# A change to a kernel

A Trainium2 kernel in raw Bass for eight cores. Each change is traced through the code before it is run; then its result is given, and at the end why.

## The inputs

From the reference program:

~~~python
kernel_name = 'mk_conv_seq_d2_conv_nhwc256_r4_4aea4e'
~~~

The reference program's inputs, by name, type and shape, before any split over the cores:

~~~text
x: float32 [32, 56, 56, 64]
L0_conv_kernel: float32 [3, 3, 64]
L1_conv_afno_w1: float32 [2, 16, 4, 32]
L1_conv_afno_b1: float32 [2, 16, 32]
L1_conv_afno_w2: float32 [2, 16, 32, 4]
L1_conv_afno_b2: float32 [2, 16, 4]
L1_conv_wq: float32 [64, 64]
L1_conv_bq: float32 [64]
L1_conv_wk: float32 [64, 64]
L1_conv_bk: float32 [64]
L1_conv_wv: float32 [64, 64]
L1_conv_bv: float32 [64]
L1_conv_lnk_g: float32 [8, 8]
L1_conv_lnk_b: float32 [8, 8]
L1_conv_lnv_g: float32 [8, 8]
L1_conv_lnv_b: float32 [8, 8]
L1_conv_wo: float32 [64, 64]
L1_conv_bo: float32 [64]
L1_conv_w_up: float32 [512, 64]
L1_conv_b_up: float32 [512]
L1_conv_w_down: float32 [64, 512]
L1_conv_b_down: float32 [64]
L1_conv_n1_g: float32 [64]
L1_conv_n1_b: float32 [64]
L1_conv_n2_g: float32 [64]
L1_conv_n2_b: float32 [64]
L1_conv_n3_g: float32 [64]
L1_conv_n3_b: float32 [64]
~~~

## The kernel

This version passes the check below. Parts that the changes do not touch are left out, as marked.

~~~python
from contextlib import ExitStack
import numpy as np
import concourse.bass as bass
import concourse.mybir as mybir
F32 = mybir.dt.float32
I32 = mybir.dt.int32
ALU = mybir.AluOpType
ACT = mybir.ActivationFunctionType
AX_X = mybir.AxisListType.X
B, H, W, C = 32, 56, 56, 64
CORES = 8
BC = B // CORES
PAIRS = BC // 2
TOK = H * W
KW = W // 2 + 1
FREQ = KW * H
NB, EXP, HEADS = 16, 8, 8
BS, DH = C // NB, C // HEADS
# ... lines 19 to 22 left out
P = 128
BANK = 512
T2 = 2 * W
NT = H // 2
CH = 8 * W
NCH = TOK // CH
QUARTERS = [(0, 7), (7, 7), (14, 7), (21, 8)]
ZT_ORDER = (0, 2, 1, 3, 4, 5, 6, 7)
KW_JOBS = [j for k, n in QUARTERS for j in ((k, 4), (k + 4, n - 4))]
assert sum(n for _, n in QUARTERS) == KW
STEPS = [(n, b) for n in range(len(QUARTERS)) for b in range(2)]
HC = 2 * NB * HID // P
ROW_TILES = P // 32
CHUNK_OF = [2 * (j % ROW_TILES) + j // ROW_TILES for j in range(HC)]
# ... lines 37 to 51 stand in the diff
UP_FIRST = [1, 2, 3, 4, 5, 6, 1, 2] + [3, 4, 5, 1, 2, 3, 4, 5]
def whole_chunks(final):
    return range(2, NCH if final else LN1_FROM)
def up_banks(final):
# ... lines 56 to 68 stand in the diff
NEXT_TAPS = (0, 2, 2, 2, 2, 0, 0)
ZW = KW * 2
DW = 2 * ZW
KP = (KW + 1) // 2
HS = 64
TAPS = [(dy, dx) for dy in range(3) for dx in range(3) if (dy, dx) != (1, 1)]
def constants():
    def angle(a, b, n):
        return 2 * np.pi * ((np.outer(a, b)) % n) / n
    k_w, k_h, pos = np.arange(KW), np.arange(H), np.arange(W)
    eye2 = np.eye(2)
    a = angle(pos, k_w, W)
    one = np.stack([np.cos(a), -np.sin(a)], -1) / np.sqrt(W)
# ... lines 82 to 96 left out
    one = np.stack([twice * np.cos(a), -twice * sin], 1) / np.sqrt(W)
# ... lines 98 to 102 left out
    def sum_to_first(n):
        rest, first = np.eye(n), np.zeros((n, n))
# ... lines 105 to 108 left out
    out = dict(
        k_dft_w=dft_w, k_dft_h=dft_h, k_idft_re=idft_h[0], k_idft_im=idft_h[1], k_idft_w=idft_w,
        k_centre=centre, k_centre_head=np.eye(P) - same_head / DH,
# ... lines 112 to 154 left out
    w_up, w_down = np.asarray(w["L1_conv_w_up"]), np.asarray(w["L1_conv_w_down"])
# ... lines 156 to 171 left out
        at, parts = 0, []
# ... lines 173 to 180 left out
def build(nc, x, out, groups, places):
    ctx = ExitStack()
    with ctx:
        def sb(name, shape, dt=F32):
            return ctx.enter_context(nc.sbuf_tensor(name, shape, dt))
        stored = ctx.enter_context(nc.semaphore("stored"))
        sems = []
        def sem(name):
            s = ctx.enter_context(nc.semaphore(name))
            sems.append(s)
            return s
        big = sb("big", [P, 2 * 2 * UC * CH])
        used = groups["prep"].shape[1]
        group_sb = {"first": sb("first_w", list(groups["first"].shape)),
                    "second": sb("second_w", list(groups["second"].shape)), "kept": sb("kept_w", list(groups["kept"].shape)),
                    "prep": big[:, 0:used]}
        wt = {n: group_sb[group][0:shape[0], at:at + shape[1]] for n, (group, at, shape) in places.items()}
# ... lines 198 to 212 left out
        xin = sb("xin", [P, TOK])
        x1 = sb("x1", [P, TOK])
        c1 = sb("c1", [P, NT * P])
# ... lines 216 to 219 left out
        tk_tile = tk[:, :].rearrange("p (t c) -> p t c", c=P)
# ... lines 221 to 239 left out
        vw = sx[:, 0:2 * FREQ].rearrange("p (h k r) -> p h k r", h=H, r=2)
        sq = sb("sq", [P, 2, BANK])
        over = sq
        ln_sum, ln_std, ln_rstd = (sb("ln_" + n, [P, NT * 2]) for n in ("sum", "std", "rstd"))
        kv_sum, kv_std = (sb("kv_" + n, [P, 2, BANK // DH]) for n in ("sum", "std"))
        tap_p = sb("tap_p", [P, (NCH - NEXT_DVE) * CH])
        kv_rstd = sb("kv_rstd", [P, 4, BANK // DH])
        eps, gelu_ready = sb("eps", [P, 1]), sb("gelu_ready", [P, 1])
        ln_half, ln_prod = sb("ln_half", [P, NT * 2]), sb("ln_prod", [P, NT * 2])
        kv_masked, kvt = sb("kv_masked", [P, P]), sb("kvt", [P, P])
# ... lines 250 to 257 stand in the diff
            "w_mm", "w_act", "w_sel", "w_fold_mm", "fold_out"))
        ln1_mm, ln1_sq, ln1_sum, ln1_std, ln1_rstd, x_norm, dw_mm, dw_out, x_kept, w_cols_out = (sem(n) for n in (
            "ln1_mm", "ln1_sq", "ln1_sum", "ln1_std", "ln1_rstd", "x_norm", "dw_mm", "dw_out", "x_kept", "w_cols_out"))
        x_in, next_done, next_tap, next_pool = (sem(n) for n in (
            "x_in", "next_done", "next_tap", "next_pool"))
        next_mm, next_out, next_sq, next_sum, next_std, next_rstd, next_norm, next_dw_mm, next_dw_out = (sem(n) for n in (
            "next_mm", "next_out", "next_sq", "next_sum", "next_std", "next_rstd", "next_norm", "next_dw_mm", "next_dw_out"))
        zt_mm, dh_mm, over_out, over_last, below_out, spec_out, spec_last, st_mm, ih_mm, v_out = (sem(n) for n in (
            "zt_mm", "dh_mm", "over_out", "over_last", "below_out", "spec_out", "spec_last", "st_mm", "ih_mm", "v_out"))
        vt_mm, iw_mm, x2_out, ln2_sq, ln2_sum, ln2_std, ln2_rstd, ln2_out, x3_mm, x3_out, ones_out = (sem(n) for n in (
            "vt_mm", "iw_mm", "x2_out", "ln2_sq", "ln2_sum", "ln2_std", "ln2_rstd", "ln2_out", "x3_mm", "x3_out", "ones_out"))
        x4_mm, ln3_sq, ln3_sum, ln3_out, ut_mm, down_mm, res_out, o_out = (sem(n) for n in (
            "x4_mm", "ln3_sq", "ln3_sum", "ln3_out", "ut_mm", "down_mm", "res_out", "o_out"))
        kv_mm, kc_out, kv_sqd, kv_summed, kv_stdd, kv_rstdd, k_hat, kv_acc = (sem(n) for n in (
            "kv_mm", "kc_out", "kv_sqd", "kv_summed", "kv_stdd", "kv_rstdd", "k_hat", "kv_acc"))
        dc_in, zw_ready, kvt_ready, kv_chain, t1_mm, t1_out, mix_mm, mix_ready = (sem(n) for n in (
            "dc_in", "zw_ready", "kvt_ready", "kv_chain", "t1_mm", "t1_out", "mix_mm", "mix_ready"))
        m_in = [[sem(f"m_in{n}_{b}") for b in range(2)] for n in range(len(QUARTERS))]
        def bank(b, n, parts=P):
            return ps[0:parts, b, 0:n]
        def quarter(n):
            k, m = QUARTERS[n]
            return slice(k * H, (k + m) * H)
        def st_pairs(g):
            return range(2 * g, min(2 * g + 2, KP))
        def moved(b, ri, cols):
            return f_mov[ri:P:2, b, cols], f_sb[b * C:(b + 1) * C, ri * FREQ + cols.start:ri * FREQ + cols.stop]
# ... lines 285 to 291 stand in the diff
                              src[:, :, :, 1:], by.broadcast_to([T2, 2, P // DH, DH - 1]), ALU.mult)\
               .then_inc(done, 1)
        def head_tiles(t, which):
            src = kc[0:T2, t % 6, :].rearrange("p (s v h d) -> p s v h d", s=2, v=2, d=DH)[:, :, which]
            by = kv_rstd[0:T2, t % 4, :].rearrange("p (s v h) -> p s v h", s=2, v=2)[:, :, which]
            return src, by.unsqueeze(3)
        def pair_rows(k):
            return HS + H if 2 * k + 1 < KW else H
        def inverse_banks(part):
# ... lines 301 to 303 left out
        def st_copy(k):
            rows, o = pair_rows(k), (k % 2) * 2 * P
            dst = tk_part[0:rows, k, :, :].rearrange("p r (g c) -> p g r c", c=16)
            src = ps[0:rows, ST_BANKS[k // 2], o:o + 2 * P].rearrange("p (g r c) -> p g r c", r=2, c=16)
            return dst, src
        def wait_shared(eng, even, odd, job):
            if job % 2 == 0:
                eng.wait_ge(even, job // 2 + 1)
            else:
                eng.wait_ge(odd, job // 2 + 1)
        def tap_area(t, row, n):
            dy, dx = TAPS[t]
            r0, r1 = max(row, 1 - dy), min(row + n, H + 1 - dy)
            c0, c1 = max(0, 1 - dx), min(W, W + 1 - dx)
            rows = xin[:, :].rearrange("p (h w) -> p h w", w=W)
            return (r0, r1, c0, c1), rows[:, r0 + dy - 1:r1 + dy - 1, c0 + dx - 1:c1 + dx - 1]
# ... lines 320 to 333 left out
        def conv_tap(dve, conv, i, row, n, done):
            to, before, src = tap_regions(conv, i, row, n)
            dve.scalar_tensor_tensor(to, src, tap_weight(i, row), before, ALU.mult, ALU.add).then_inc(done, 1)
# ... lines 337 to 339 left out
        def deviations(act, first, last, done):
            at = slice(first * 8, last * 8)
            act.activation(ln_std[0:T2, at], ln_sum[0:T2, at], ACT.Sqrt, bias=eps[0:T2, :]).then_inc(done, 1)
# ... lines 343 to 349 stand in the diff
        PREP_BANK, FOLD_BANK = 7, 4
        KV_BIASES = 7
        def conv_place(r):
            return parts[:, r * CH:(r + 1) * CH]
        def first_sync(sp):
            sp.dma_start(group_sb["first"][:, :], groups["first"]).then_inc(first_in, 16)
            for row, n, arrived in X_PARTS:
                at = slice(row * W, (row + n) * W)
                sp.dma_start(xin[:, at], x[0, :, at]).then_inc(arrived, 16)
            sp.dma_start(group_sb["second"][:, :], groups["second"]).then_inc(second_in, 16)
            sp.dma_start(group_sb["prep"][:, :], groups["prep"]).then_inc(prep_in, 16)
            sp.dma_start(group_sb["kept"][:, :], groups["kept"]).then_inc(kept_in, 16)
        def first_gpsimd(pool):
# ... lines 363 to 366 left out
            pool.wait_ge(second_in, 16)
            pool.tensor_tensor(y_b[:, :], col["b_down"], col["n3_b"], ALU.add)
            pool.tensor_scalar(dc_b[:, :], col["n1_b"], float(np.sqrt(W)), None, ALU.mult)
            pool.tensor_scalar(dc_s[:, :], col["n1_b"], float(np.sqrt(TOK)), None, ALU.mult)
            pool.wait_ge(kept_in, 16)
            pool.tensor_scalar(shrink_lo[:, :], wt["b_l2"][:, :], -1.0, -LAM, ALU.mult, ALU.add)
            pool.tensor_scalar(over_b[:, :], wt["b_l2"][:, :], -LAM, None, ALU.add)
            pool.tensor_scalar(plus_b[:, :], wt["b_l2"][:, :], LAM, None, ALU.add)
            for n in ("r_lnk_g", "r_lnk_b"):
# ... lines 376 to 397 stand in the diff
                pe.wait_ge(conv_act, 4)
# ... lines 399 to 409 stand in the diff
                for s in range(4):
                    t = 4 * LN1_ORDER[i] + s
                    mm = pe.matmul(ps[0:T2, LN1_BANKS[i], s * P:(s + 1) * P], x1[:, t * T2:(t + 1) * T2],
                                   wt["k_centre"][:, :], start=True, stop=True)
                mm.then_inc(ln1_mm, 1)
            def rows_dft(i):
                pe.wait_ge(x_norm, i + 1)
                pe.wait_ge(x_kept, i + 1)
                for s in range(4):
                    mm = pe.matmul(ps[:, LN1_BANKS[i], s * DW:(s + 1) * DW], tk_tile[0:T2, 4 * LN1_ORDER[i] + s, :],
                                   wt["k_dft_w"][:, :], start=True, stop=True)
                mm.then_inc(dw_mm, 1)
            def weight_products():
                pe.wait_ge(prep_in, 16)
# ... lines 424 to 428 left out
                for u in range(UC):
                    mm = pe.matmul(ps[:, PREP_BANK, 3 * P + 3 + u:3 * P + 4 + u], wt["w_up"][:, u * P:(u + 1) * P],
                                   wt["w_n3_b0"][:, :], start=True, stop=True)
                mm.then_inc(w_mm, 1)
            def folded_weights():
# ... lines 434 to 439 left out
                pe.matmul(ps[:, FOLD_BANK, 2 * P:3 * P], rest_g[:, :], wt["k_centre"][:, :], start=True, stop=False)
                pe.matmul(ps[:, FOLD_BANK, 2 * P:3 * P], o_sel[:, :], wt["k_centre"][:, :], start=False, stop=True)
                pe.matmul(ps[:, FOLD_BANK, 3 * P:4 * P], v_fix[:, :], wo_c[:, :], start=True, stop=False)
                pe.matmul(ps[:, FOLD_BANK, 3 * P:4 * P], v_first[:, :], wo_c[:, :], start=False, stop=True)
# ... lines 444 to 453 stand in the diff
            weight_products()
            for i in range(7):
                rows_dft(i)
            folded_weights()
        def first_scalar(act):
            act.wait_ge(eps_set, 1)
            act.activation(ln_std[:, 0:1], eps[:, :], ACT.Sqrt)
            def conv_copy(r):
                act.wait_ge(conv_mm, 1)
                act.activation(conv_place(r), bank(r, CH), ACT.Copy).then_inc(conv_act, 1)
# ... lines 464 to 469 left out
            def keep(i):
                g = LN1_ORDER[i]
                act.wait_ge(ln1_mm, i + 1)
                act.activation(c1[0:T2, g * BANK:(g + 1) * BANK], bank(LN1_BANKS[i], BANK, T2), ACT.Copy).then_inc(x_kept, 1)
# ... lines 474 to 482 left out
            def layer1_sign(oi):
                dst, src = (a[:, :].rearrange("p (c o m) -> p c o m", o=2, m=C)[:, :, oi, :] for a in (l1_w, wt["w_l1"]))
# ... lines 485 to 596 left out
        def pair_programs(pair):
# ... lines 598 to 619 left out
            def wait_relu(eng, job):
                step, c = divmod(job, HC)
                on_dve = sum(len(chunks) for chunks in RELU_DVE[:step]) + sum(d <= c for d in RELU_DVE[step])
                if c in RELU_DVE[step]:
                    eng.wait_ge(relu_dve, on_dve)
                else:
                    eng.wait_ge(relu_act, job + 1 - on_dve)
# ... lines 627 to 635 left out
            def ln1_product(pe, x1_next, g):
                if g == 0:
                    pe.wait_ge(next_done, len(TAPS))
                if g < 2:
                    pe.wait_ge(o_out, groups_done + LN1_FROM - 1)
                if g == NEXT_DVE:
                    pe.wait_ge(next_pool, len(TAPS))
                if g >= 2:
                    pe.wait_ge(next_out, g - 1)
                for s in range(4):
                    t = 4 * g + s
                    mm = pe.matmul(ps[0:T2, NEXT_BANKS[g % 2], s * P:(s + 1) * P], x1_next[:, t * T2:(t + 1) * T2],
                                   wt["k_centre"][:, :], start=True, stop=True)
                mm.then_inc(next_mm, 1)
# ... lines 650 to 655 left out
            def ln1_squares_sum(dve, g):
                dve.wait_ge(next_sq, g + 1)
                dve.tensor_copy(c1[0:T2, g * BANK:(g + 1) * BANK], bank(NEXT_BANKS[g % 2], BANK, T2)).then_inc(next_out, 1)
                squares_sum(dve, g, sq[0:T2, g % 2, :], next_sum)
# ... lines 660 to 664 left out
            DW_BANKS = (2, 3, 4, 7, 5)
            def row_transform(pe, g):
# ... lines 667 to 669 left out
                for s in range(4):
                    mm = pe.matmul(ps[:, DW_BANKS[g % 5], s * DW:(s + 1) * DW], tk_tile[0:T2, 4 * g + s, :],
# ... lines 672 to 678 left out
            def pair_sync(sp):
                if not final:
                    sp.wait_ge(conv_mm, 1)
                    sp.wait_ge(conv_done, len(DVE_ROWS) * len(TAPS))
                    sp.dma_start(xin[:, :], x[pair + 1, :, :]).then_inc(x_in, 16)
                for n in range(len(QUARTERS)):
                    sp.wait_ge(f_act, n + 1)
                    sp.wait_ge(f_dve, n + 1)
                    for b in range(2):
                        for ri in range(2):
                            sp.dma_start(*moved(b, ri, quarter(n))).then_inc(m_in[n][b], 16)
                for c, n in STORES:
                    at = slice(c * CH, (c + n) * CH)
                    sp.wait_ge(o_out, groups_done + c + n)
                    sp.dma_start(out[pair, :, at], ostage[:, at]).then_inc(stored, 16)
            def pair_tensor(pe):
                pe.wait_ge(spectrum_copied, NT // 4)
                for g in ZT_ORDER:
                    first, n = KW_JOBS[g]
                    if pair > 0 and g == DOWN_BANKS[False][NCH - 1]:
                        pe.wait_ge(o_out, groups_done)
                    if pair == 0 and g == FOLD_BANK:
                        pe.wait_ge(fold_out, 1)
                    for i, k in enumerate(range(first, first + n)):
                        mm = pe.transpose(ps[0:T2, g, i * P:(i + 1) * P], flat[:, k * T2:(k + 1) * T2], eye[:, :])
# ... lines 704 to 715 stand in the diff
                    if sub == 0:
# ... lines 717 to 728 stand in the diff
                        pe.matmul(bank(l1_bank(step, j), cols), l1_w[rows, sub * P:(sub + 1) * P], f_mov[rows, b, quarter(n)],
                                  start=True, stop=True).then_inc(l1_mm, 1)
                def layer2(step, half):
                    cols = QUARTERS[STEPS[step][0]][1] * H
                    if half == 0 and step < LAST_STEP:
                        wait_relu(pe, (step + 1) * HC)
                    for last in (2, 3):
                        wait_relu(pe, step * HC + half * ROW_TILES + last)
                    for q in range(ROW_TILES):
                        j = half * ROW_TILES + q
                        c = CHUNK_OF[j]
                        mm = pe.matmul(ps[32 * q:32 * q + 32, l2_bank(step), 0:cols],
                                       wt["w_l2"][:, c * 32:(c + 1) * 32], f_hid[:, step % 2, j, 0:cols],
                                       start=(half == 0), stop=(half == 1))
                    if half == 1:
                        mm.then_inc(l2_mm, 1)
                def spectrum_transposes(g):
                    if g < 6:
                        wait_relu(pe, LAST_STEP * HC + 2 + g)
                    last = min(max(2 * k + 1 for k in st_pairs(g)), KW - 1)
# ... lines 749 to 752 left out
                    for k in st_pairs(g):
                        n = pair_rows(k)
                        for b in range(2):
                            o, at = ((k % 2) * 2 + b) * P, (b * KW + 2 * k) * HS
                            mm = pe.transpose(ps[0:n, ST_BANKS[g], o:o + P], sx[:, at:at + n], eye[:, :])
                    mm.then_inc(st_mm, 1)
# ... lines 759 to 764 stand in the diff
                for half in range(2):
                    layer2(LAST_STEP, half)
                for g in range(8):
                    spectrum_transposes(g)
                for part in range(4):
                    wait_shared(pe, st_act, st_dve, 2 * part)
                    wait_shared(pe, st_act, st_dve, 2 * part + 1)
                    last = [ks[-1] for _, ks, _ in inverse_banks(part)]
                    for i in range(4):
                        for ri, name in enumerate(("k_idft_re", "k_idft_im")):
                            for odd in range(2):
                                k = 8 * part + 2 * i + odd
                                if k < KW:
                                    rows = slice(odd * HS, odd * HS + H)
                                    mm = pe.matmul(ps[:, ST_BANKS[2 * part + odd], i * T2:(i + 1) * T2],
                                                   tk_part[rows, k // 2, ri, :], wt[name][rows, :],
                                                   start=(ri == 0), stop=(ri == 1))
                                    if ri == 1 and k in last:
                                        mm.then_inc(ih_mm, 1)
                pe.wait_ge(v_out, steps_done + 8)
                def rows_back(g):
                    for s in range(4):
                        t = 4 * g + s
                        mm = pe.matmul(ps[0:DW, g, s * P:(s + 1) * P], sx[:, t * DW:(t + 1) * DW], wt["k_centre"][:, :],
                                       start=True, stop=True)
                    mm.then_inc(vt_mm, 1)
# ... lines 791 to 797 left out
                def kv(t):
                    held = KV_BANKS[t % len(KV_BANKS)]
                    pe.wait_ge(x3_out, groups_done + max(t // 2 + 1, held + 1 if held < NCH else 0))
                    if t >= len(KV_BANKS):
                        pe.wait_ge(kc_out, jobs_done + t - len(KV_BANKS) + 1)
                    for s in range(2):
                        at = (2 * t + s) * T2
                        mm = pe.matmul(ps[0:T2, held, s * 2 * P:(s + 1) * 2 * P], x3[:, at:at + T2],
                                       kv_w[:, :], start=True, stop=True)
                    mm.then_inc(kv_mm, 1)
# ... lines 808 to 810 left out
                def kv_products(t):
                    if t == 0:
                        pe.wait_ge(x3_out, groups_done + NCH)
                    pe.wait_ge(k_hat, jobs_done + t + 1)
                    wait_values(pe, t)
                    for s in range(2):
                        mm = pe.matmul(bank(6, P + 2), vhat[0:T2, t % 3, s, :], khat[0:T2, t % 3, s, :],
                                       start=(t == 0 and s == 0), stop=(t == KV_JOBS - 1 and s == 1))
                    mm.then_inc(kv_acc, 1)
                for t in range(NT // 4 + 5):
                    if t < NT // 4:
                        rows_back(t)
                    if 2 <= t < NT // 4 + 2:
# ... lines 824 to 829 stand in the diff
                            mm = pe.transpose(ps[:, g, s * T2:(s + 1) * T2], tk_tile[0:T2, 4 * g + s, :],
                                              eye[0:T2, 0:T2])
                        mm.then_inc(x3_mm, 1)
                    if t >= 6:
                        kv(t - 6)
                for t in range(KV_AHEAD, KV_JOBS + KV_LAG):
                    if t < KV_JOBS:
# ... lines 837 to 843 stand in the diff
                pe.matmul(bank(0, P), kvt[:, :], wo_v[:, :], start=True, stop=True).then_inc(t1_mm, 1)
                keep_busy(1)
                pe.wait_ge(t1_out, pair + 1)
                pe.matmul(bank(1, P), wq_g[:, :], t1[:, :], start=True, stop=True).then_inc(mix_mm, 1)
                keep_busy(1)
                def u_transposes(c):
                    pe.wait_ge(ln3_out, groups_done + c + 1)
                    if c >= 1:
                        wait_u(pe, c - 1)
                    for s in range(4):
                        mm = pe.transpose(ps[:, XT_BANK, s * T2:(s + 1) * T2], tk_tile[0:T2, 4 * c + s, :],
                                          eye[0:T2, 0:T2])
                    mm.then_inc(ut_mm, 1)
                pe.wait_ge(mix_ready, pair + 1)
                for g in range(NT // 4):
                    for s in range(4):
                        mm = pe.matmul(ps[0:T2, g, s * P:(s + 1) * P], x3[:, (4 * g + s) * T2:(4 * g + s + 1) * T2], mix[:, :],
                                       start=True, stop=True)
                    mm.then_inc(x4_mm, 1)
                u_transposes(0)
                def up(c, jobs):
                    for j in jobs:
                        job, (u, b) = c * 2 * UC + j, divmod(j, 2)
                        if banks[job] in banks[:job]:
                            pe.wait_ge(gelu_out, last_up(banks[job], job))
                        elif banks[job] < NT // 4:
                            pe.wait_ge(x4_kept, banks[job])
                        if c in whole_chunks(final) and j == 2 * UC - 1:
                            pe.wait_ge(o_out, groups_done + c - 1)
                        elif c == NCH - 1 and banks[job] == 7:
                            pe.wait_ge(o_out, groups_done + 5)
                        if j == 0:
                            wait_u(pe, c)
                        rows = slice(b * C, (b + 1) * C)
                        pe.matmul(bank(banks[job], CH), up_w[rows, u * P:(u + 1) * P], u_sb[rows, c % U_SLOTS, :],
                                  start=True, stop=True).then_inc(up_mm, 1)
                def down(c, u):
                    pe.wait_ge(gelu_out, 2 * UC * c + 2 * u + 2)
                    if u == 0 and down_banks[c] == XT_BANK:
                        wait_u(pe, NCH - 1)
                    elif u == 0:
                        if c >= 1:
                            pe.wait_ge(gelu_out, last_up(down_banks[c], 2 * UC * min(c + 2, NCH)))
                        if c >= 2 and down_banks[c] >= 6:
                            pe.wait_ge(o_out, groups_done + c - 1)
                    for b in range(2):
                        mm = pe.matmul(ps[b * C:(b + 1) * C, down_banks[c], 0:CH],
                                       wt["w_down"][:, u * C:(u + 1) * C], m_hid[:, c % 2, 2 * u + b, :],
                                       start=(u == 0), stop=(u == UC - 1))
                    if u == UC - 1:
                        mm.then_inc(down_mm, 1)
# ... lines 895 to 897 left out
                for half in range(2):
                    for u in (2 * half, 2 * half + 1):
                        down(0, u)
                    up(1, range(4 * half, 4 * half + 4))
                    if half == 0:
                        u_transposes(2)
                for c in whole_chunks(final):
                    up(c, range(2 * UC))
                    if c + 1 < NCH:
                        u_transposes(c + 1)
# ... lines 908 to 927 stand in the diff
                    pe.wait_ge(gelu_out, NCH * 2 * UC)
                    pe.wait_ge(o_out, groups_done + LN1_FROM)
                    for g in range(NT // 4):
                        row_transform(pe, g)
                    down(NCH - 1, UC - 1)
            def pair_scalar(act):
                for g in range(0, 8, 2):
                    first, n = KW_JOBS[g]
                    act.wait_ge(zt_mm, steps_done + ZT_ORDER.index(g) + 1)
                    act.activation(tk_tile[0:T2, first:first + n, :],
                                   bank(g, n * P, T2).rearrange("p (k c) -> p k c", c=P), ACT.Copy).then_inc(zt_act, 1)
                for g in range(0, 8, 2):
# ... lines 940 to 942 left out
                    act.activation(*frequencies(g), ACT.Copy).then_inc(f_act, 1)
# ... lines 944 to 952 left out
                def above(step):
                    n, b = STEPS[step]
                    first, count = QUARTERS[n]
# ... lines 956 to 999 left out
                for t in range(NT // 4 + 2):
# ... lines 1001 to 1004 left out
                    if t < NT // 4:
                        act.wait_ge(x2_out, groups_done + t + 1)
                        if t >= 2:
                            act.wait_ge(ln2_sum, groups_done + t - 1)
                        act.activation(sq[0:T2, t % 2, :], bank(t, BANK, T2), ACT.Square, scale=C ** -0.5).then_inc(ln2_sq, 1)
                    if 1 <= t <= NT // 4:
                        act.wait_ge(ln2_sum, groups_done + t)
                        deviations(act, t - 1, t, ln2_std)
                    if t >= 2:
                        g = t - 2
                        act.wait_ge(x3_mm, groups_done + g + 1)
                        act.activation(x3[:, g * CH:(g + 1) * CH], bank(g, CH), ACT.Copy).then_inc(x3_out, 1)
# ... lines 1017 to 1025 left out
                def ln3_square(g):
                    act.wait_ge(x4_mm, groups_done + g + 1)
                    act.activation(x4_sq[0:T2, g, :], bank(g, BANK, T2), ACT.Square, scale=C ** -0.5).then_inc(ln3_sq, 1)
                def x4_copy(g):
                    act.activation(tk[0:T2, g * BANK:(g + 1) * BANK], bank(g, BANK, T2), ACT.Copy).then_inc(x4_kept, 1)
                def u_copy(c):
                    act.wait_ge(ut_mm, groups_done + c + 1)
                    wait_u_slot(act, c)
# ... lines 1034 to 1042 stand in the diff
                    if c == 1:
                        act.wait_ge(ln3_sum, groups_done + NT // 4)
                    if c >= 2:
                        act.wait_ge(down_mm, groups_done + c - 1)
                    for j in range(2 * UC):
                        job = c * 2 * UC + j
# ... lines 1049 to 1056 stand in the diff
                    deviations(act, 0, NT // 4, next_std)
                    for g in range(NT // 4):
                        row_transform_copy(act, g)
            def pair_vector(dve):
                if pair == 0:
                    dve.wait_ge(cols_out, 1)
                for g in range(1, 8, 2):
                    first, n = KW_JOBS[g]
                    dve.wait_ge(zt_mm, steps_done + ZT_ORDER.index(g) + 1)
                    dve.tensor_copy(tk_tile[0:T2, first:first + n, :],
# ... lines 1067 to 1075 stand in the diff
                    cols = QUARTERS[STEPS[step][0]][1] * H
                    wait_hid_slot(dve, step)
                    for c in range(HC):
                        if c in RELU_DVE[step]:
                            job = step * HC + c
                            dve.wait_ge(l1_mm, job + 1)
                            dve.tensor_scalar(f_hid[:, step % 2, c, 0:cols], bank(l1_bank(step, c), cols),
                                              wt["b_l1"][:, CHUNK_OF[c]:CHUNK_OF[c] + 1], 0.0, ALU.add, ALU.max)\
                               .then_inc(relu_dve, 1)
                def band(step):
                    n, b = STEPS[step]
                    first, count = QUARTERS[n]
# ... lines 1088 to 1090 left out
                    dve.tensor_scalar(over[:, step % 2, 0:count * H].rearrange("p (k h) -> p k h", h=H),
                                      spec[:, b, first:first + count, 0:H], 0.0, 2 * LAM, ALU.max, ALU.min).then_inc(over_out, 1)
                def shrink_last():
                    n, b = STEPS[LAST_STEP]
                    first, count = QUARTERS[n]
                    src, above = (a.rearrange("p (k h) -> p k h", h=H) for a in (
                        bank(l2_bank(LAST_STEP), count * H), over[:, LAST_STEP % 2, 0:count * H]))
                    dve.wait_ge(over_last, pair + 1)
                    dve.scalar_tensor_tensor(spec[:, b, first:first + count, 0:H], src, shrink_lo[:, :], above,
                                             ALU.subtract, ALU.min).then_inc(spec_last, 1)
                def spectrum_copies(g):
                    dve.wait_ge(st_mm, steps_done + g + 1)
                    for k in st_pairs(g):
                        cp = dve.tensor_copy(*st_copy(k))
# ... lines 1105 to 1110 stand in the diff
                spectrum_copies(1)
                for g in range(3, 8, 2):
                    spectrum_copies(g)
                dve.wait_ge(zw_ready, pair + 1)
                for part in range(4):
                    for i, (_, ks, held) in enumerate(inverse_banks(part)):
                        at = slice(ks[0], ks[-1] + 1, 2)
                        rows = vw[:, :, at, :].rearrange("p h k r -> p k h r")
                        dve.wait_ge(ih_mm, steps_done + 2 * part + i + 1)
                        dve.tensor_tensor(rows, bank(held, len(ks) * T2).rearrange("p (k h r) -> p k h r", h=H, r=2),
                                          zw[:, at, :, :], ALU.add).then_inc(v_out, 1)
                def rows_copy(g):
                    dve.wait_ge(vt_mm, groups_done + g + 1)
# ... lines 1124 to 1187 left out
                def ln3_inverses(batch):
                    first, last = LN3_BATCHES[batch]
                    at = slice(first * 8, last * 8)
                    half, y, prod = (a[0:T2, at] for a in (ln_half, ln_rstd, ln_prod))
# ... lines 1192 to 1206 left out
                def ln3_norm(g):
# ... lines 1208 to 1211 left out
                    dve.tensor_tensor(
                        to, to if g >= 1 else bank(g, BANK, T2).rearrange("p (n c) -> p n c", c=C),
                        ln_rstd[0:T2, g * 8:(g + 1) * 8].unsqueeze(2).broadcast_to([T2, 8, C]), ALU.mult)\
                       .then_inc(ln3_out, 1)
                def u_copy(c):
                    dve.wait_ge(ut_mm, groups_done + c + 1)
                    wait_u_slot(dve, c)
                    dve.tensor_copy(u_sb[:, c % U_SLOTS, :], bank(XT_BANK, CH)).then_inc(u_dve, 1)
                def output(c):
                    at = slice(c * CH, (c + 1) * CH)
                    dve.wait_ge(down_mm, groups_done + c + 1)
                    dve.wait_ge(res_out, groups_done + c + 1)
                    dve.tensor_tensor(ostage[:, at], bank(down_banks[c], CH), ostage[:, at], ALU.add).then_inc(o_out, 1)
# ... lines 1225 to 1235 left out
                taps_done = 0
                for c in range(NCH):
                    if U_ACT < c + 1 < NCH and (final or c not in whole_chunks(final)):
# ... lines 1239 to 1244 stand in the diff
                                dve.wait_ge(next_done, t)
                            conv_tap(dve, x1, t, 0, 8 * NEXT_DVE, next_done)
# ... lines 1247 to 1260 stand in the diff
                    dve.wait_ge(next_rstd, 1)
                    for g in range(NT // 4):
                        ln1_norm(dve, g)
                output(NCH - 1)
            def pair_gpsimd(pool):
                def next_taps(taps):
                    rows = (8 * NEXT_DVE, H - 8 * NEXT_DVE)
                    for t in taps:
                        to, before, src = tap_regions(x1, t, *rows)
# ... lines 1270 to 1272 left out
                        pool.tensor_scalar(product, src, tap_weight(t, rows[0]), None, ALU.mult).then_inc(next_tap, 1)
# ... lines 1274 to 1279 left out
                for step in range(LAST_STEP):
                    n, b = STEPS[step]
                    first, count = QUARTERS[n]
                    part = spec[:, b, first:first + count, 0:H]
# ... lines 1284 to 1292 left out
                for t in range(KV_JOBS):
# ... lines 1294 to 1297 left out
                    src, by = head_tiles(t, 0)
# ... lines 1299 to 1302 left out
                def residual(c):
                    if c == 0 and pair > 0:
                        pool.wait_ge(stored, 16 * len(STORES) * pair)
# ... lines 1306 to 1308 left out
                for c in range(NCH):
                    residual(c)
            return pair_sync, pair_tensor, pair_scalar, pair_vector, pair_gpsimd
        programs = [pair_programs(pair) for pair in range(PAIRS)]
        all_sems = range(sems[0].num, sems[-1].num + 1)
        assert len(all_sems) == len(sems)
        with nc.Block() as block:
            @block.sync
            def _(sp):
# ... lines 1318 to 1324 stand in the diff
                for _, pair_tensor, _, _, _ in programs:
                    pair_tensor(pe)
            @block.scalar
            def _(act):
                first_scalar(act)
                for _, _, pair_scalar, _, _ in programs:
                    pair_scalar(act)
            @block.vector
            def _(dve):
                first_vector(dve)
                for _, _, _, pair_vector, _ in programs:
                    pair_vector(dve)
            @block.gpsimd
            def _(pool):
                first_gpsimd(pool)
# ... lines 1340 to 1345 stand in the diff
    nc = _bacc.Bacc("TRN2", target_bir_lowering=False, num_devices=CORES)
    images = np.asarray(inputs["x"]).reshape(CORES, PAIRS, 2, TOK, C).transpose(0, 1, 2, 4, 3)
    images = np.ascontiguousarray(images).reshape(CORES, PAIRS, P, TOK)
    joined, places = packed({**constants(), **laid_out(inputs)})
    x = nc.dram_tensor("in_x_dram", (PAIRS, P, TOK), F32, kind="ExternalInput").ap()
    groups = {n: nc.dram_tensor(f"in_{n}_dram", a.shape, F32, kind="ExternalInput").ap() for n, a in joined.items()}
    out = nc.dram_tensor("out_0_dram", (PAIRS, P, TOK), F32, kind="ExternalOutput").ap()
# ... lines 1353 to 1357 left out
~~~

## The check

Each version is built for the chip and then run in the instruction-level simulator with its race detector on. The run must end, and the outputs must be finite and agree with the reference within bounds. A version can fail by a data race, a semaphore race, a deadlock, NaN or inf, wrong values, a read of memory that it has not written, or a refusal by the build. The simulator fills memory that was never written with NaN and refuses most reads of bytes that still belong to an earlier tile.

## Change 1, to the kernel above

~~~diff
--- before.py
+++ after.py
@@ -37,15 +37,19 @@
 LAST_STEP = len(STEPS) - 1
 def l1_bank(step, j):
     return (step + j) % 8
+LATE = 7
+def dh_bank(g):
+    return l1_bank(0, 0) if g == LATE else g
 def l2_bank(step):
     return l1_bank(step + 1, 0)
 ST_BANKS = [l1_bank(LAST_STEP, j) for j in range(2, HC)] + [l2_bank(LAST_STEP - 1), l2_bank(LAST_STEP)]
 POOL_TAPS_FIRST = 5
 UC = FF // P
 KV_JOBS = NT // 2
-KV_AHEAD, KV_LAG = 6, 6
+KV_AHEAD, KV_LAG, KV_FILL = 6, 6, 3
 KV_BANKS = (7, 0, 1, 2, 3, 4, 5)
 VT_DVE = (1, 3)
+WAITED = {4: 2, 5: 2, 6: 1}
 LN1_FROM = NCH - 2
 XT_BANK = 0
 DOWN_BANKS = {False: (7, 6, 7, 6, 7, 0, 1), True: (7, 6, 7, 6, 7, 6, 7)}
@@ -56,13 +60,17 @@
     down, banks = DOWN_BANKS[final], list(UP_FIRST)
     for c in whole_chunks(final):
         banks += [down[c - 1]] + [1 + (6 * (c - 2) + i) % 5 for i in range(6)] + [down[c]]
-    return banks if final else banks + [4, 1, 2, 3, 4, 1, 2, 3] + [4, 1, 2, 3, 4, 7, 2, 3]
+    return banks if final else banks + 2 * [7, 1, 2, 3, 4, 7, 1, 2]
 UP_BANKS = {final: up_banks(final) for final in (False, True)}
 U_SLOTS = 3
 U_ACT = 1
 LN3_BATCHES = ((0, 2), (2, 7))
 NEWTON_STEPS = 3
 NEXT_BANKS = (5, 6)
+NEXT_GROUPS = {LN1_FROM: ((0, 1), (), (), (2, 3)), LN1_FROM + 1: ((4, 5), (6,), (), ())}
+NEXT_FIRST = {LN1_FROM: 2, LN1_FROM + 1: 3}
+def next_groups(c):
+    return [g for part in NEXT_GROUPS[c] for g in part]
 NEXT_DVE = NCH - 2
 STORES = ((0, 3), (3, 2), (5, 1), (6, 1))
 VALUES_DVE = tuple(range(3, KV_JOBS, 3)) + (KV_JOBS - 1,)
@@ -250,8 +258,8 @@
         t1 = sb("t1", [P, P])
         mix = sb("mix", [P, P])
         ps = ctx.enter_context(nc.psum_tensor("ps", [P, 8, BANK], F32))
-        first_in, second_in, mid_in, top_in, low_in, prep_in, kept_in = (sem(n) for n in (
-            "first_in", "second_in", "mid_in", "top_in", "low_in", "prep_in", "kept_in"))
+        first_in, second_in, lanes_free, mid_in, half_in, top_in, low_in, prep_in, kept_in = (sem(n) for n in (
+            "first_in", "second_in", "lanes_free", "mid_in", "half_in", "top_in", "low_in", "prep_in", "kept_in"))
         diag_out, conv_mm, conv_act, conv_done, eps_set, cols_out = (sem(n) for n in (
             "diag_out", "conv_mm", "conv_act", "conv_done", "eps_set", "cols_out"))
         w_mm, w_act, w_sel, w_fold_mm, fold_out = (sem(n) for n in (
@@ -285,7 +293,7 @@
         def frequencies(g):
             first, n = KW_JOBS[g]
             return (f_sb.rearrange("p (r k h) -> p k r h", r=2, h=H)[:, first:first + n],
-                    bank(g, n * T2).rearrange("p (k r h) -> p k r h", r=2, h=H))
+                    bank(dh_bank(g), n * T2).rearrange("p (k r h) -> p k r h", r=2, h=H))
         def norm_values(eng, t, done):
             src, by = head_tiles(t, 1)
             eng.tensor_tensor(vhat[0:T2, t % 3, :, :].rearrange("p s (h d) -> p s h d", d=DH)[:, :, :, 1:],
@@ -343,7 +351,7 @@
         def inverses(dve, first, last, done):
             at = slice(first * 8, last * 8)
             dve.reciprocal(ln_rstd[0:T2, at], ln_std[0:T2, at]).then_inc(done, 1)
-        X_PARTS = ((47, 9, low_in), (15, 32, mid_in), (0, 15, top_in))
+        X_PARTS = ((47, 9, low_in), (15, 18, mid_in), (33, 14, half_in), (0, 15, top_in))
         DVE_ROWS = ((48, 8), (0, 16))
         PE_BLOCK = 2
         LN1_ORDER, LN1_BANKS = (6, 0, 1, 2, 3, 4, 5), (4, 5, 6, 0, 1, 2, 3)
@@ -376,22 +384,22 @@
                 last = pool.tensor_tensor(wt[n][:, :], wt[n][:, :], wt["k_head_mask"][:, :], ALU.mult)
             last.then_inc(cols_out, 1)
         def first_tensor(pe):
-            def conv_taps(which):
+            def conv_taps(half, which):
                 for t in which:
                     for c in range(4):
-                        row = 8 * (PE_BLOCK + c)
+                        row = 8 * PE_BLOCK + 16 * half + 4 * c
                         if t < 0:
-                            area = (row, row + 8, 0, W)
-                            src = xin[:, :].rearrange("p (h w) -> p h w", w=W)[:, row:row + 8, :]
+                            area = (row, row + 4, 0, W)
+                            src = xin[:, :].rearrange("p (h w) -> p h w", w=W)[:, row:row + 4, :]
                         else:
-                            area, src = tap_area(t, row, 8)
-                        r0, r1, c0, c1 = (area[0] - row, area[1] - row, area[2], area[3])
+                            area, src = tap_area(t, row, 4)
+                        r0, r1, c0, c1 = (area[0] - row + 4 * half, area[1] - row + 4 * half, area[2], area[3])
                         for r in range(4):
                             lanes = slice(32 * r, 32 * r + 32)
                             to = ps[32 * c:32 * c + 32, r, 0:CH].rearrange("p (h w) -> p h w", w=W)[:, r0:r1, c0:c1]
                             mm = pe.matmul(to, diag[lanes, (t + 1) * 32:(t + 2) * 32], src[lanes],
                                            start=(t < 0), stop=(t == len(TAPS) - 1))
-                if t == len(TAPS) - 1:
+                if half == 1 and t == len(TAPS) - 1:
                     mm.then_inc(conv_mm, 1)
             def centre_tiled():
                 pe.wait_ge(prep_in, 16)
@@ -399,11 +407,17 @@
                 for s in range(4):
                     for r in range(4):
                         for c in range(4):
-                            lanes = slice(32 * c, 32 * c + 32)
-                            mm = pe.matmul(ps[0:T2, c, s * P:(s + 1) * P], conv_place(r)[lanes, s * T2:(s + 1) * T2],
+                            tile = (s + 2 * (c // 2)) % 4
+                            half, row = divmod(8 * c + 2 * tile, 16)
+                            lanes = slice(32 * (row // 4), 32 * (row // 4) + 32)
+                            at = (2 * half + row % 4 // 2) * T2
+                            mm = pe.matmul(ps[0:T2, c, tile * P:(tile + 1) * P], conv_place(r)[lanes, at:at + T2],
                                            wt["k_centre4"][lanes, r * P:(r + 1) * P], start=(r == 0), stop=(r == 3))
                             if s == r == 3:
                                 mm.then_inc(ln1_mm, 1)
+                    if s == 1:
+                        mm.then_inc(lanes_free, 1)
+                        pe.wait_ge(lanes_free, 1)
             def centre(i):
                 pe.wait_ge(second_in, 16)
                 pe.wait_ge(conv_done, len(TAPS) * (1 if LN1_ORDER[i] == 6 else 2))
@@ -444,10 +458,12 @@
                 pe.matmul(ps[:, PREP_BANK, 0:P], wt["w_wqT"][:, :], rest_g[:, :], start=True, stop=True).then_inc(w_fold_mm, 1)
             pe.wait_ge(diag_out, 1)
             pe.wait_ge(mid_in, 16)
+            conv_taps(0, range(-1, len(TAPS)))
+            pe.wait_ge(half_in, 16)
             pe.wait_ge(low_in, 16)
-            conv_taps(range(-1, 5))
+            conv_taps(1, range(-1, 2))
             centre(0)
-            conv_taps(range(5, len(TAPS)))
+            conv_taps(1, range(2, len(TAPS)))
             centre(1)
             centre(2)
             centre_tiled()
@@ -704,12 +720,15 @@
                     mm.then_inc(zt_mm, 1)
                 if pair == 0:
                     pe.wait_ge(kept_in, 16)
-                for g, (first, n) in enumerate(KW_JOBS):
+                def column_transform(g):
+                    first, n = KW_JOBS[g]
                     wait_shared(pe, zt_act, zt_dve, g)
                     for i, k in enumerate(range(first, first + n)):
-                        mm = pe.matmul(ps[:, g, i * T2:(i + 1) * T2], tk_tile[0:T2, k, :],
+                        mm = pe.matmul(ps[:, dh_bank(g), i * T2:(i + 1) * T2], tk_tile[0:T2, k, :],
                                        wt["k_dft_h"][:, :], start=True, stop=True)
                     mm.then_inc(dh_mm, 1)
+                for g in range(LATE):
+                    column_transform(g)
                 def layer1(step, sub):
                     n, b = STEPS[step]
                     cols = QUARTERS[n][1] * H
@@ -717,12 +736,14 @@
                         pe.wait_ge(m_in[n][b], 32 * (pair + 1))
                     for g in range(ROW_TILES):
                         j = sub * ROW_TILES + g
-                        if step == 0:
+                        if step == 0 and j == LATE:
+                            wait_shared(pe, zt_act, zt_dve, LATE)
+                        elif step == 0:
                             wait_shared(pe, f_act, f_dve, j)
                         elif j < HC - 1:
                             wait_relu(pe, (step - 1) * HC + j + 1)
                         elif step == 1:
-                            wait_relu(pe, 0)
+                            wait_shared(pe, f_act, f_dve, LATE)
                         else:
                             pe.wait_ge(below_out, shrunk + step - 1)
                         rows = slice(32 * g, 32 * g + 32)
@@ -759,6 +780,9 @@
                 for step in range(len(STEPS)):
                     for sub in range(2):
                         layer1(step, sub)
+                    if step == 0:
+                        wait_relu(pe, 0)
+                        column_transform(LATE)
                     if step >= 1:
                         for half in range(2):
                             layer2(step - 1, half)
@@ -824,6 +848,11 @@
                         image_rows(t - 2)
                     if t >= 5:
                         g = t - 5
+                        if g in WAITED:
+                            held = KV_BANKS[g - 1]
+                            pe.wait_ge(x3_out, groups_done + held + 1)
+                            for _ in range(WAITED[g]):
+                                pe.matmul(bank(held, 2 * P), wt["k_centre"][:, :], wt["w_down"][:, 0:2 * P], start=True, stop=True)
                         pe.wait_ge(ln2_out, groups_done + g + 1)
                         pe.wait_ge(ones_out, groups_done + g + 1)
                         for s in range(4):
@@ -837,7 +866,7 @@
                         kv(t)
                     if t >= KV_LAG:
                         kv_products(t - KV_LAG)
-                    if t >= KV_JOBS:
+                    if KV_JOBS <= t < KV_JOBS + KV_FILL:
                         keep_busy(1)
                 keep_busy(1)
                 pe.wait_ge(kvt_ready, pair + 1)
@@ -908,20 +937,20 @@
                     for u in range(UC):
                         down(c - 1, u)
                 for c in range(whole_chunks(final)[-1] + 1, NCH):
-                    for half in range(2):
-                        us = (2 * half, 2 * half + 1)
-                        for u in us:
-                            up(c, (2 * u, 2 * u + 1))
-                        if half == 0 and c + 1 < NCH:
-                            u_transposes(c + 1)
-                        if (c, half) == (LN1_FROM, 0) and not final:
-                            pe.wait_ge(ln3_out, groups_done + NT // 4)
-                        for u in us:
-                            if (c - LN1_FROM) * UC + u in range(NT // 4) and not final:
-                                ln1_product(pe, x1, (c - LN1_FROM) * UC + u)
-                        if c >= 2:
-                            for u in us:
-                                down(c - 1, u)
+                    up(c, range(2 * UC))
+                    if c + 1 < NCH:
+                        u_transposes(c + 1)
+                    first, second, _, last = NEXT_GROUPS[c]
+                    for g in first:
+                        ln1_product(pe, x1, g)
+                    for u in (0, 1):
+                        down(c - 1, u)
+                    for g in second:
+                        ln1_product(pe, x1, g)
+                    for u in (2, 3):
+                        down(c - 1, u)
+                    for g in last:
+                        ln1_product(pe, x1, g)
                 for u in range(UC if final else UC - 1):
                     down(NCH - 1, u)
                 if not final:
@@ -1034,9 +1063,9 @@
                     act.activation(u_sb[:, c % U_SLOTS, :], bank(XT_BANK, CH), ACT.Copy).then_inc(u_act, 1)
                 act.activation(gelu_ready[:, :], eps[:, :], ACT.Gelu)
                 for g in range(NT // 4):
-                    ln3_square(g)
                     if g == NT // 4 - 1:
                         u_copy(0)
+                    ln3_square(g)
                     if g >= 1:
                         x4_copy(g)
                 for c in range(NCH):
@@ -1049,8 +1078,8 @@
                         act.wait_ge(up_mm, job + 1)
                         act.activation(m_hid[:, c % 2, j, :], bank(banks[job], CH), ACT.Gelu,
                                        bias=up_b[:, j // 2:j // 2 + 1]).then_inc(gelu_out, 1)
-                        g = (c - LN1_FROM) * UC + (j - 3) // 2
-                        if not final and j % 2 == 1 and 0 <= g < NT // 4:
+                    if not final and c >= LN1_FROM:
+                        for g in next_groups(c):
                             ln1_square(act, g)
                 if not final:
                     act.wait_ge(next_sum, NT // 4)
@@ -1067,9 +1096,11 @@
                                     bank(g, n * P, T2).rearrange("p (k c) -> p k c", c=P)).then_inc(zt_dve, 1)
                 dve.wait_ge(dh_mm, steps_done + 1)
                 dve.tensor_scalar(ps[:, 0, 0:1], ps[:, 0, 0:1], dc_s[:, :], None, ALU.add).then_inc(dc_in, 1)
-                for g in range(1, 8, 2):
+                def frequency_copy(g):
                     dve.wait_ge(dh_mm, steps_done + g + 1)
                     dve.tensor_copy(*frequencies(g)).then_inc(f_dve, 1)
+                for g in range(1, LATE, 2):
+                    frequency_copy(g)
                 dve.wait_ge(zt_mm, steps_done + 1)
                 dve.tensor_scalar(zw[:, 0, :, 0], zw[:, 0, :, 0], dc_b[:, :], None, ALU.add).then_inc(zw_ready, 1)
                 def hidden(step):
@@ -1105,6 +1136,8 @@
                     cp.then_inc(st_dve, 1)
                 for step in range(len(STEPS)):
                     hidden(step)
+                    if step == 0:
+                        frequency_copy(LATE)
                     if step >= 1:
                         band(step - 1)
                 shrink_last()
@@ -1239,6 +1272,8 @@
                         u_copy(c + 1)
                     if not final:
                         for t in range(taps_done, taps_done + NEXT_TAPS[c]):
+                            if c == 1 and t == taps_done + 1:
+                                output(0)
                             if t == 0:
                                 dve.wait_ge(x_in, 16)
                             else:
@@ -1247,14 +1282,14 @@
                             if c in whole_chunks(final) and t == taps_done:
                                 u_copy(c + 1)
                         taps_done += NEXT_TAPS[c]
-                    if c >= 1 and (final or c < LN1_FROM):
+                    if c >= 1 and (final or 1 < c < LN1_FROM):
                         output(c - 1)
-                    if not final:
-                        for u in range(UC):
-                            if c >= LN1_FROM and u == UC - 1:
-                                output(c - 1)
-                            if (c - LN1_FROM) * UC + u in range(NT // 4):
-                                ln1_squares_sum(dve, (c - LN1_FROM) * UC + u)
+                    if not final and c >= LN1_FROM:
+                        for g in next_groups(c)[:NEXT_FIRST[c]]:
+                            ln1_squares_sum(dve, g)
+                        output(c - 1)
+                        for g in next_groups(c)[NEXT_FIRST[c]:]:
+                            ln1_squares_sum(dve, g)
                 if not final:
                     dve.wait_ge(next_std, 1)
                     inverses(dve, 0, NT // 4, next_rstd)
@@ -1318,7 +1353,6 @@
                 first_sync(sp)
                 for pair_sync, _, _, _, _ in programs:
                     pair_sync(sp)
-                sp.wait_ge(stored, 16 * PAIRS * len(STORES))
             @block.tensor
             def _(pe):
                 first_tensor(pe)
@@ -1340,6 +1374,10 @@
                 for _, _, _, _, pair_gpsimd in programs:
                     pair_gpsimd(pool)
         nc.all_engine_barrier(sems_to_clear=all_sems)
+        with nc.Block() as block:
+            @block.sync
+            def _(sp):
+                sp.wait_ge(stored, 16 * PAIRS * len(STORES))
 def kernel(**inputs):
     import concourse.bacc as _bacc
     from concourse.bass_utils import run_bass_kernel_spmd as _run
~~~

### Trace

1. Hunks in order.
 - Constants: `LATE`, `dh_bank`, `KV_FILL`, `WAITED`. Non-final up banks for chunks 5 and 6 become 7,1,2,3,4,7,1,2. `NEXT_GROUPS`, `NEXT_FIRST`.
 - Semaphores `lanes_free`, `half_in`.
 - `frequencies` reads `dh_bank(g)`.
 - The x load becomes four parts.
 - `conv_taps` in two halves; `centre_tiled` remapped with a PE self-wait.
 - Column transform 7 deferred into bank 0; `layer1` waits change.
 - Dummy matmuls for g=4,5,6; fewer `keep_busy`.
 - PE tail for chunks 5 and 6 reordered and an `ln3_out` wait dropped.
 - ACT: `u_copy(0)` moved, squares grouped after the gelus.
 - DVE: `frequency_copy(LATE)` moved, `output(0)` inside the taps, squares regrouped.
 - `stored` wait moved behind the barrier.

2. Does half 0 read rows not loaded? It computes rows 16..31 and reads 15..32. `(15, 18, mid_in)` loads exactly 15..32. Half 1 reads 31..48: mid, 33..46 from `half_in`, 47 up from `low_in`, all waited before `conv_taps(1, ...)`. DVE rows 0..15 need 15 and 16, still in the mid part. The four parts sum to 56 rows. The reload of xin waits `conv_mm`, raised only with half 1, after PE's wait on `half_in`.

3. Accumulation in banks 0..3. Half 0 writes image rows 0..3 of each bank region, half 1 writes rows 4..7 (`+ 4 * half`). The start of half 1 clears the bank's bits on its quadrant, but half 0 is complete, and the Trainium skill (PSUM page) states bits are cleared, not data. Bank r is written by row tile r only. `centre(0)` between the taps writes bank 4. `conv_mm` rises once, at half 1, t=7.

4. `centre_tiled` mapping. c=0, s=0: tile 0, half 0, row 0, lanes 0, at 0. c=1, s=3: tile 3, row 14, lanes 96, at = (0+1)*T2: conv block 3 holds rows 12..15, so 14 is its third row. c=2, s=0: tile 2, 16+4=20, half 1, row 4, lanes 32, at 2*T2. Correct. c=3, s=3: tile 1, 26, half 1, row 10, lanes 64, at 3*T2. Correct. The body of `k_centre4` is left out; the lane slice for each r needs it replicated over the four lane blocks, which its per-lane use already implies.

5. Row-tile collisions. Bank 0 takes lanes 0 at s=0,1 and lanes 32 at s=2,3; bank 1 takes 64 then 96; bank 2 takes 32 then 0; bank 3 takes 96 then 64. One bank quadrant must not be written by two row tiles of one tiling mode at once. The change of tile falls exactly between s=1 and s=2, where `mm.then_inc(lanes_free, 1)` and `pe.wait_ge(lanes_free, 1)` stand. The increment sits on the last matmul, and matmuls complete in order, so every earlier write has landed. Each bank has one open group at a time.

6. Deferred transform. `f_dve`, `zt_dve` and their ACT partners are not among the printed semaphores, and their waits carry no pair offset; their creation is left out. Within a pair: transposes of job 7 lie in bank 7, and step 0 j=7 waits `zt_dve` 4 before overwriting it. Banks 0..6 wait for their own frequency copies. After step 0, `wait_relu(pe, 0)` frees bank 0, then 4*112=448 columns go there. DVE copies it after `hidden(0)`. Step 1, j=7 uses bank (1+7)%8=0 and waits the LATE copy. Step 1, j=0 uses bank 1 and waits relu job 1.

7. Can this cycle? DVE `hidden(0)` needs only step 0 products, which need `m_in[0][0]`, hence `f_act` 1 and `f_dve` 1. `frequency_copy(LATE)` needs relu 0, which comes from earlier work. Quarter 3's DMA waits `f_dve` 4 and is first needed at step 6. No cycle in printed lines. The late read of tk columns 25..28 precedes any printed writer of tk. ACT lines 944 to 952 are left out.

8. Dummy matmuls. g=4,5,6 give held = 2,3,4 with waits `x3_out` 3,4,5. At t=9,10,11 the following kv(3),(4),(5) use those same banks and make those same waits. The x3 copies 2,3,4 need `x3_mm` 3,4,5, issued at t=7,8,9, so nothing waits on itself. The dummy's content in partitions 0..111 is overwritten by kv with start=True. Operands are [128,128] and [128,256]; w_down has UC*C=256 columns.

9. Up banks. Job 40 in bank 7 waits gelu of job 39; job 39 had waited `o_out` 3, covering down(2). down(4) in bank 7 waits last_up(7,48), job 45. Job 48 waits gelu 46 and, by the `banks[job] == 7` branch, `o_out` 5, so down(4)'s result was read. down(6) in bank 1 waits job 54.

10. Next-pair groups. g=0 in bank 5: last up there is job 35; job 40 already waited gelu 40. g=1 in bank 6 waits `o_out` 4, output(3). Chunk 5: PE issues g0, g1, down(4), then g2 (`next_out` 1) and g3 (`next_out` 2). ACT squares 0..3 come after gelu 47, whose products are all issued. DVE does 0,1, output(4), 2,3; output(4) needs down(4), issued before g2. Chunk 6: g4, g5, half of down(5), g6 (`next_out` 5), rest; DVE 4,5,6, output(5). Job 48 needs output(4), behind groups 0 and 1 only. No loop closes. Is the dropped `ln3_out` wait missing? `u_transposes(6)` makes that same wait of 7 just before g0.

11. Outputs. Non-final: output(0) at c=1, t=1; 1,2,3 at c=2..4; 4, 5, then 6. Each once, in order. The final pair's tail range is range(7,7), empty. output(0) needs down(0), which waits only on gelus; the u_copy(2) ahead needs a transpose PE issues in that stage.

12. ACT `u_copy(0)` before `ln3_square(6)`: it waits `ut_mm` 1, thus `ln3_out` 1. Batch 0 covers groups 0 and 1. If DVE summed group 6 before norm 0 this would deadlock; the order at lines 1225 to 1235 is left out, so it stays a residual risk.

13. `stored` is made outside `sems`, so `sems_to_clear` does not touch it; 4 stores * 2 * 16 = 128 is reached. Stores in flight over the barrier raise only `stored`, and the wait still precedes the end, inside the context. The new names are appended through `sem()`, keeping the range contiguous.

14. Weighing: no fault is found in the printed lines. The riskiest new access is the tiled centre's change of row tile in one bank, closed by `pe.wait_ge(lanes_free, 1)`. The remaining doubt is a deadlock through the moved `u_copy(0)`. The forecast is a pass.

Verdict before the run: it passes the check (chance of passing: 84 in 100).

### Result

The version passed the check.

## Why change 1 passed

A near version failed with a data race:

~~~text
PsumBankConflict: PSUM bank conflict (core 0): PE WRITE(ps) and the earlier PE WRITE(ps) both use PSUM bank 0, partitions 0-31, and nothing orders them: the earlier instruction is PE instruction #329 and engine PE is only synchronized with PE instructions through #292. PSUM collision: two Tensor Engine matmuls from different row tiles (stationary operands at SBUF partitions 0 and 32, tiling mode 32x128) write the same PSUM bank quadrant (partitions 0-111 and 0-111) without ordering. The PE array runs different row tiles of one tiling mode concurrently; on trn2 this is NRT error 1004 (PSUM_COLLISION) at 4 or more fp32 columns per matmul and silently wrong sums at 1-2 columns.
[cut]
~~~

From that version to this one:

~~~diff
--- before.py
+++ after.py
@@ -47,5 +47,5 @@
 UC = FF // P
 KV_JOBS = NT // 2
-KV_AHEAD, KV_LAG = 6, 6
+KV_AHEAD, KV_LAG, KV_FILL = 6, 6, 3
 KV_BANKS = (7, 0, 1, 2, 3, 4, 5)
 VT_DVE = (1, 3)
@@ -259,6 +259,6 @@
         mix = sb("mix", [P, P])
         ps = ctx.enter_context(nc.psum_tensor("ps", [P, 8, BANK], F32))
-        first_in, second_in, mid_in, half_in, top_in, low_in, prep_in, kept_in = (sem(n) for n in (
-            "first_in", "second_in", "mid_in", "half_in", "top_in", "low_in", "prep_in", "kept_in"))
+        first_in, second_in, lanes_free, mid_in, half_in, top_in, low_in, prep_in, kept_in = (sem(n) for n in (
+            "first_in", "second_in", "lanes_free", "mid_in", "half_in", "top_in", "low_in", "prep_in", "kept_in"))
         diag_out, conv_mm, conv_act, conv_done, eps_set, cols_out = (sem(n) for n in (
             "diag_out", "conv_mm", "conv_act", "conv_done", "eps_set", "cols_out"))
@@ -416,4 +416,7 @@
                             if s == r == 3:
                                 mm.then_inc(ln1_mm, 1)
+                    if s == 1:
+                        mm.then_inc(lanes_free, 1)
+                        pe.wait_ge(lanes_free, 1)
             def centre(i):
                 pe.wait_ge(second_in, 16)
@@ -864,5 +867,5 @@
                     if t >= KV_LAG:
                         kv_products(t - KV_LAG)
-                    if t >= KV_JOBS:
+                    if KV_JOBS <= t < KV_JOBS + KV_FILL:
                         keep_busy(1)
                 keep_busy(1)
@@ -1061,7 +1064,7 @@
                 act.activation(gelu_ready[:, :], eps[:, :], ACT.Gelu)
                 for g in range(NT // 4):
-                    ln3_square(g)
                     if g == NT // 4 - 1:
                         u_copy(0)
+                    ln3_square(g)
                     if g >= 1:
                         x4_copy(g)
~~~

The riskiest place is `centre_tiled`, where `lanes = slice(32 * (row // 4), ...)` makes one bank take two row tiles. For c=0, s=0 and s=1 read lanes 0, while s=2 and s=3 read lanes 32, all writing `ps[0:T2, 0, ...]`. Banks 1, 2 and 3 switch at the same point: 64 to 96, 32 to 0, and 96 to 64.

The message states the deciding rule, and the PSUM page agrees: different row tiles of one tiling mode run concurrently and may not write one bank quadrant unordered. Queue order is not enough.

The near version lacked `mm.then_inc(lanes_free, 1)` and `pe.wait_ge(lanes_free, 1)` after s=1. Its message names bank 0, SBUF partitions 0 and 32, and PSUM partitions 0-111, which is T2 = 112. That fits the c=0 switch. Instruction #329 is the earlier write of the pair, so it is likely an s=0 or s=1 matmul of c=0, and the later write one of s=2 or s=3; the message does not name the loop trip.

Here the last s=1 matmul raises the semaphore. The TensorE page says matmuls end in program order, so all s=0 and s=1 writes have landed before s=2 starts. Within each half the lanes of a bank do not change. The `KV_FILL` and `u_copy(0)` edits do not touch this pair. The chip outcome is not run.

The trace in hindsight. The forecast was right. Step 5 decided it: it listed the lane change in all four banks and closed it with the `lanes_free` wait, the lines the near version lacked. 

Step 4 assumed that `k_centre4` is replicated over the lane blocks; its body is left out. Steps 6 and 7 leaned on unprinted semaphore creation and ACT lines. Step 12 left the DVE order open. The passing run settles these for the simulator: values agree, and moving `u_copy(0)` before `ln3_square(6)` does not deadlock.

To carry over. When a remap makes matmuls from different 32-partition row tiles write one PSUM bank quadrant, list the lanes per bank over the loop. Check that a completion wait or an explicit drain, not queue order, stands at each switch between row tiles of one tiling mode.
